# Reordering the layer-1 uses of the shared PSUM bank across the expert pipeline, and splitting the last expert's tail into column halves

A Trainium2 kernel in raw Bass, reviewed for correctness before it was run.

## The reference

~~~python
import numpy as np
import jax
import jax.numpy as jnp
def _softmax(x, axis=-1):
    return jax.nn.softmax(x, axis=axis)
def _gelu(x):
    return jax.nn.gelu(x, approximate=True)
def _silu(x):
    return jax.nn.silu(x)
def _sigmoid(x):
    return jax.nn.sigmoid(x)
def _layernorm(x, axis=-1, eps=1e-05):
    m = jnp.mean(x, axis=axis, keepdims=True)
    v = jnp.var(x, axis=axis, keepdims=True)
    return (x - m) / jnp.sqrt(v + eps)
def _scatter_add(tgt, idx, src, axis=0):
    return tgt.at[idx].add(src)
def _segment_sum(src, seg, n):
    return jax.ops.segment_sum(src, seg, n)
kernel_name = 'mk_recurrent_d2_jaxref_r8_e3209c'
def setup_inputs(seed: int=0):
    np.random.seed(seed)
    _w = jnp.asarray
    def _L0_attn_setup():
        import jax, jax.numpy as jnp
        import numpy as np
        import math
        DIM_EMB = 128
        DIM_QK = 128
        DIM_V = 128
        NORM_FACT = 1.0 / math.sqrt(DIM_EMB)
        key = jax.random.key(seed)
        k0, k1, k2, k3 = jax.random.split(key, 4)
        x = jax.random.normal(k0, (4, 512, DIM_EMB), dtype=jnp.float32)
        s = 1.0 / math.sqrt(DIM_EMB)
        Wq = jax.random.uniform(k1, (DIM_QK, DIM_EMB), jnp.float32, -s, s)
        Wk = jax.random.uniform(k2, (DIM_QK, DIM_EMB), jnp.float32, -s, s)
        Wv = jax.random.uniform(k3, (DIM_V, DIM_EMB), jnp.float32, -s, s)
        return {'x': x, 'Wq': Wq, 'Wk': Wk, 'Wv': Wv}
    _L0_attn_in = _L0_attn_setup()
    def _L0_ffn_setup():
        import jax, jax.numpy as jnp
        import numpy as np
        B, S, H, F, G = (8, 256, 128, 512, 128)
        EPS = 1e-05
        def _dequant(q, scales, g):
            K, N = q.shape
            w = (q.astype(jnp.float32) - 128.0).reshape(K // g, g, N) * scales[:, None, :]
            return w.reshape(K, N)
        key = jax.random.key(seed)
        ks = jax.random.split(key, 8)
        x = jax.random.normal(ks[0], (B, S, H), dtype=jnp.float32)
        ln_gamma = jnp.ones((H,), jnp.float32)
        ln_beta = jnp.zeros((H,), jnp.float32)
        fc1_q = jax.random.randint(ks[1], (H, F), 0, 32, dtype=jnp.int32)
        fc2_q = jax.random.randint(ks[2], (F, H), 0, 32, dtype=jnp.int32)
        fc1_scales = jax.random.uniform(ks[3], (H // G, F), jnp.float32) * 0.02 + 0.001
        fc2_scales = jax.random.uniform(ks[4], (F // G, H), jnp.float32) * 0.02 + 0.001
        fc1_bias = jax.random.normal(ks[5], (F,), jnp.float32) * 0.02
        fc2_bias = jax.random.normal(ks[6], (H,), jnp.float32) * 0.02
        return {'x': x, 'ln_gamma': ln_gamma, 'ln_beta': ln_beta, 'fc1_q': fc1_q, 'fc1_scales': fc1_scales, 'fc1_bias': fc1_bias, 'fc2_q': fc2_q, 'fc2_scales': fc2_scales, 'fc2_bias': fc2_bias}
    _L0_ffn_in = _L0_ffn_setup()
    def _L1_attn_setup():
        import jax, jax.numpy as jnp
        import numpy as np
        NUM_HEADS = 16
        key = jax.random.key(seed)
        k1, k2, k3 = jax.random.split(key, 3)
        S, B, E = (256, 4, 128)
        std = float(np.sqrt(2.0 / (E + E)))
        query = jax.random.normal(k1, (S, B, E), dtype=jnp.float32)
        in_proj_weight = jax.random.normal(k2, (3 * E, E), dtype=jnp.float32) * std
        in_proj_bias = jnp.zeros((3 * E,), dtype=jnp.float32)
        out_proj_weight = jax.random.normal(k3, (E, E), dtype=jnp.float32) * std
        out_proj_bias = jnp.zeros((E,), dtype=jnp.float32)
        return {'query': query, 'in_proj_weight': in_proj_weight, 'in_proj_bias': in_proj_bias, 'out_proj_weight': out_proj_weight, 'out_proj_bias': out_proj_bias}
    _L1_attn_in = _L1_attn_setup()
    def _L1_ffn_setup():
        import jax, jax.numpy as jnp
        import numpy as np
        B, S, H, E, I, K = (2, 256, 128, 8, 128, 2)
        ALPHA, LIMIT = (1.702, 7.0)
        key = jax.random.key(seed)
        ks = jax.random.split(key, 5)
        sc = 0.02
        return {'hidden_states': jax.random.normal(ks[0], (B, S, H), jnp.float32), 'router_weight': jax.random.normal(ks[1], (H, E), jnp.float32) * sc, 'gate_up_proj': jax.random.normal(ks[2], (E, H, 2 * I), jnp.float32) * sc, 'gate_up_proj_bias': jnp.zeros((E, 2 * I), jnp.float32), 'down_proj': jax.random.normal(ks[3], (E, I, H), jnp.float32) * sc, 'down_proj_bias': jnp.zeros((E, H), jnp.float32)}
    _L1_ffn_in = _L1_ffn_setup()
    _d = {'L0_attn_x': _L0_attn_in['x'], 'L0_attn_Wq': _L0_attn_in['Wq'], 'L0_attn_Wk': _L0_attn_in['Wk'], 'L0_attn_Wv': _L0_attn_in['Wv'], 'L0_ffn_ln_gamma': _L0_ffn_in['ln_gamma'], 'L0_ffn_ln_beta': _L0_ffn_in['ln_beta'], 'L0_ffn_fc1_q': _L0_ffn_in['fc1_q'], 'L0_ffn_fc1_scales': _L0_ffn_in['fc1_scales'], 'L0_ffn_fc1_bias': _L0_ffn_in['fc1_bias'], 'L0_ffn_fc2_q': _L0_ffn_in['fc2_q'], 'L0_ffn_fc2_scales': _L0_ffn_in['fc2_scales'], 'L0_ffn_fc2_bias': _L0_ffn_in['fc2_bias'], 'L1_attn_in_proj_weight': _L1_attn_in['in_proj_weight'], 'L1_attn_in_proj_bias': _L1_attn_in['in_proj_bias'], 'L1_attn_out_proj_weight': _L1_attn_in['out_proj_weight'], 'L1_attn_out_proj_bias': _L1_attn_in['out_proj_bias'], 'L1_ffn_router_weight': _L1_ffn_in['router_weight'], 'L1_ffn_gate_up_proj': _L1_ffn_in['gate_up_proj'], 'L1_ffn_gate_up_proj_bias': _L1_ffn_in['gate_up_proj_bias'], 'L1_ffn_down_proj': _L1_ffn_in['down_proj'], 'L1_ffn_down_proj_bias': _L1_ffn_in['down_proj_bias']}
    _x0 = _d['L0_attn_x']
    _d['L0_attn_x'] = jax.random.normal(jax.random.fold_in(jax.random.key(seed), 1), (2, 1024, 128), dtype=_x0.dtype)
    del _x0
    return _d
def reference(L0_attn_x, L0_attn_Wq, L0_attn_Wk, L0_attn_Wv, L0_ffn_ln_gamma, L0_ffn_ln_beta, L0_ffn_fc1_q, L0_ffn_fc1_scales, L0_ffn_fc1_bias, L0_ffn_fc2_q, L0_ffn_fc2_scales, L0_ffn_fc2_bias, L1_attn_in_proj_weight, L1_attn_in_proj_bias, L1_attn_out_proj_weight, L1_attn_out_proj_bias, L1_ffn_router_weight, L1_ffn_gate_up_proj, L1_ffn_gate_up_proj_bias, L1_ffn_down_proj, L1_ffn_down_proj_bias):
    def _L0_attn_ref(x, Wq, Wk, Wv):
        import jax, jax.numpy as jnp
        import numpy as np
        import math
        DIM_EMB = 128
        DIM_QK = 128
        DIM_V = 128
        NORM_FACT = 1.0 / math.sqrt(DIM_EMB)
        q = jnp.einsum('bne,de->bnd', x, Wq)
        k = jnp.einsum('bne,de->bnd', x, Wk)
        v = jnp.einsum('bne,de->bnd', x, Wv)
        logits = jnp.einsum('bnd,bmd->bnm', q, k)
        score = jax.nn.softmax(logits, axis=-1) * NORM_FACT
        att = jnp.einsum('bnm,bmv->bnv', score, v)
        return att
    def _L0_ffn_ref(x, ln_gamma, ln_beta, fc1_q, fc1_scales, fc1_bias, fc2_q, fc2_scales, fc2_bias):
        import jax, jax.numpy as jnp
        import numpy as np
        B, S, H, F, G = (8, 256, 128, 512, 128)
        EPS = 1e-05
        def _dequant(q, scales, g):
            K, N = q.shape
            w = (q.astype(jnp.float32) - 128.0).reshape(K // g, g, N) * scales[:, None, :]
            return w.reshape(K, N)
        residual = x
        mu = jnp.mean(x, axis=-1, keepdims=True)
        var = jnp.mean(jnp.square(x - mu), axis=-1, keepdims=True)
        h = (x - mu) * jax.lax.rsqrt(var + EPS) * ln_gamma + ln_beta
        hf = h.reshape(-1, H)
        w1 = _dequant(fc1_q, fc1_scales, G)
        y = hf @ w1 + fc1_bias
        y = jax.nn.silu(y)
        w2 = _dequant(fc2_q, fc2_scales, G)
        z = y @ w2 + fc2_bias
        return residual + 0.5 * z.reshape(residual.shape)
    def _L1_attn_ref(query, in_proj_weight, in_proj_bias, out_proj_weight, out_proj_bias):
        import jax, jax.numpy as jnp
        import numpy as np
        NUM_HEADS = 16
        S, B, E = query.shape
        H = NUM_HEADS
        hd = E // H
        scale = hd ** (-0.5)
        lin = jnp.einsum('sbe,fe->sbf', query, in_proj_weight) + in_proj_bias
        lin = lin.reshape(S, B * H, 3, hd)
        q = lin[:, :, 0, :]
        k = lin[:, :, 1, :]
        v = lin[:, :, 2, :]
        scores = jnp.einsum('sbd,tbd->bst', q, k) * scale
        attn = jax.nn.softmax(scores.astype(jnp.float32), axis=-1).astype(scores.dtype)
        ctx = jnp.einsum('bst,tbd->sbd', attn, v).reshape(S, B, E)
        out = jnp.einsum('sbe,fe->sbf', ctx, out_proj_weight) + out_proj_bias
        return out
    def _L1_ffn_ref(hidden_states, router_weight, gate_up_proj, gate_up_proj_bias, down_proj, down_proj_bias):
        import jax, jax.numpy as jnp
        import numpy as np
        B, S, H, E, I, K = (2, 256, 128, 8, 128, 2)
        ALPHA, LIMIT = (1.702, 7.0)
        Bt, St, Ht = hidden_states.shape
        x = hidden_states.reshape(-1, Ht)
        T = x.shape[0]
        logits = x @ router_weight
        top_vals, top_idx = jax.lax.top_k(logits, K)
        scores = jax.nn.softmax(top_vals, axis=-1)
        w = jnp.zeros((T, E), x.dtype).at[jnp.arange(T)[:, None], top_idx].set(scores)
        gu = jnp.einsum('th,ehf->tef', x, gate_up_proj) + gate_up_proj_bias
        gate = gu[..., ::2]
        up = gu[..., 1::2]
        gate = jnp.minimum(gate, LIMIT)
        up = jnp.clip(up, -LIMIT, LIMIT)
        glu = gate * jax.nn.sigmoid(gate * ALPHA)
        act = (up + 1.0) * glu
        down = jnp.einsum('tei,eih->teh', act, down_proj) + down_proj_bias
        out = jnp.einsum('te,teh->th', w, down)
        return out.reshape(Bt, St, Ht)
    x = L0_attn_x
    xn = _layernorm(x, axis=-1)
    s = _L0_attn_ref(xn, L0_attn_Wq, L0_attn_Wk, L0_attn_Wv)
    g = _silu(_L0_ffn_ref(xn, L0_ffn_ln_gamma, L0_ffn_ln_beta, L0_ffn_fc1_q, L0_ffn_fc1_scales, L0_ffn_fc1_bias, L0_ffn_fc2_q, L0_ffn_fc2_scales, L0_ffn_fc2_bias))
    x = x + s * g
    xn = _layernorm(x, axis=-1)
    s = _L1_attn_ref(xn, L1_attn_in_proj_weight, L1_attn_in_proj_bias, L1_attn_out_proj_weight, L1_attn_out_proj_bias)
    g = _silu(_L1_ffn_ref(xn, L1_ffn_router_weight, L1_ffn_gate_up_proj, L1_ffn_gate_up_proj_bias, L1_ffn_down_proj, L1_ffn_down_proj_bias))
    x = x + s * g
    return x
_drawn_inputs = setup_inputs
def setup_inputs(seed=0):
    import zlib
    import numpy as np
    out = dict(_drawn_inputs(seed))
    spreads = {'L0_ffn_ln_gamma': (1.0, 0.2),
     'L0_ffn_ln_beta': (0.0, 0.1),
     'L1_attn_in_proj_bias': (0.0, 0.8),
     'L1_attn_out_proj_bias': (0.0, 0.8),
     'L1_ffn_gate_up_proj_bias': (0.0, 0.8),
     'L1_ffn_down_proj_bias': (0.0, 0.317)}
    factors = {'L0_ffn_fc1_bias': 8.0,
     'L0_ffn_fc2_bias': 8.0,
     'L1_ffn_gate_up_proj': 8.0,
     'L1_ffn_down_proj': 7.788}
    for name, (base, spread) in spreads.items():
        noise = np.random.default_rng([zlib.crc32(name.encode()), seed]).standard_normal(out[name].shape)
        drawn = base * np.exp(spread * noise) if base else spread * noise
        out[name] = jnp.asarray(drawn.astype(out[name].dtype))
    for name, factor in factors.items():
        out[name] = (out[name] * factor).astype(out[name].dtype)
    return out
~~~

## The kernel before

This version passed the check below.

Parts that the change does not touch are left out, as marked.

~~~python
from contextlib import ExitStack
import concourse.bass as bass
from concourse import mybir
P = 128
TOKENS = 2048
TILES = TOKENS // P
BATCHES = 2
BT = TILES // BATCHES
KEYS = TOKENS // BATCHES
CHUNK = 512
CHUNKS = TOKENS // CHUNK
CT = CHUNK // P
FFN = 512
FB = FFN // P
EXPERTS = 8
HEADS = 16
HD = P // HEADS
EPS = 1e-5
NORM_FACT = float(P) ** -0.5
HEAD_SCALE = float(HD) ** -0.5
ZERO_POINT = 128.0
ALPHA, LIMIT = 1.702, 7.0
RSQRT_MAGIC = float(0x5F3759DF)
LOWEST = -3.0e38
GAMMA, BETA, FC1B, BQ, BV, BO, GB = 0, 1, 2, 6, 7, 8, 9
UB = GB + EXPERTS
VECS = UB + EXPERTS
WQ, WK, WVT = 0, 1, 2
IQ, IK, IV, OUT = 0, 1, 2, 3
F_ORDER = (1, 2, 3, 0)
BESIDE = 8
def build(nc, x, w0, w1s, vecs, q1, q2, s1, s2, b2, gup, down, db, out):
    f32, f16, i32 = mybir.dt.float32, mybir.dt.float16, mybir.dt.int32
    ALU = mybir.AluOpType
    ACT = mybir.ActivationFunctionType
    AX = mybir.AxisListType
# ... lines 37 to 40 left out
    with ctx:
        def sb(name, shape, dt=f32):
            return ctx.enter_context(nc.sbuf_tensor(name, shape, dt))
        def sem(name):
            return ctx.enter_context(nc.semaphore(name))
# ... lines 46 to 116 left out
        gup_lo = sb("gup_lo", [P, EXPERTS, 2, P], f16)
        down_sb = sb("down_sb", [P, EXPERTS, P])
        db_sb = sb("db_sb", [2 * EXPERTS, P])
        db_hi = sb("db_hi", [2 * EXPERTS, P], f16)
# ... lines 121 to 135 left out
        BE = [P, BT, EXPERTS]
# ... lines 137 to 140 left out
        w16 = sb("w16", [P, TILES, 2 * EXPERTS], f16)
        wT16 = sb("wT16", [2 * EXPERTS, TOKENS], f16)
        def pair(big, k):
            return big[:, k * 2 * CT:(k + 1) * 2 * CT, :].rearrange("p (j t) d -> p j (t d)", j=2)
        g_c, g_s = pair(gate0, 0), sb("g_s", [P, 2, CHUNK])
        u_b, u_c = pair(x_sb, 0), sb("u_c", [P, 2, CHUNK])
        glu, act32, actw = yT[:, 0:2, :], yT[:, 2:4, :], hT32
        o_sum = sb("o_sum", [P, CHUNK])
        o_th = sb("o_th", [P, CHUNK])
        gT = sb("gT", [P, CHUNK])
        prodT = sb("prodT", [P, CHUNK])
        S = [ctx.enter_context(nc.psum_tensor(f"S{i}", [P, 2 * CHUNK], f32)) for i in range(2)]
        T0, T1, O, X = (ctx.enter_context(nc.psum_tensor(n, [P, CHUNK], f32))[:, :]
                        for n in ("T0", "T1", "O", "X"))
        T = (T0, T1)
        SH = [S[0][:, 0:CHUNK], S[0][:, CHUNK:2 * CHUNK], S[1][:, 0:CHUNK], S[1][:, CHUNK:2 * CHUNK]]
        FC2_BANK = [SH[0]] * (CHUNKS - 1) + [X]
        USES = (
            (0, 3, "middle", "columns", 2, 0), (0, 4, "middle", "dk", 0, 0),
            (0, 5, "start", "q", 0, 0), (0, 5, "middle", "q", 0, 1),
            (0, 6, "start", "dv", 0, 0), (0, 6, "middle", "v1", 0, 0),
            (0, 7, "start", "columns", 3, 0), (0, 7, "middle", "headsum", 0, 0),
            (1, 0, "start", "dk", 1, 0), (1, 0, "middle", "router", 0, 0),
            (1, 1, "start", "headsum", 0, 1), (1, 1, "middle", "q", 1, 0),
            (1, 2, "start", "q", 1, 1), (1, 2, "middle", "out", 0, 0),
            (1, 3, "start", "v1", 1, 0), (1, 3, "middle", "dv", 1, 0),
            (1, 4, "start", "headsum", 1, 0), (1, 4, "middle", "headsum", 1, 1),
            (1, 5, "start", "out", 0, 1), (1, 5, "middle", "weights", 0, 0),
            (1, 6, "middle", "out", 1, 0), (1, 7, "start", "rows", 0, 0),
            (CHUNKS, 0, "start", "out", 1, 1))
        ADV_AT = {(1, 0): ((0, 0),), (1, 1): ((0, 1),), (1, 4): ((1, 0),), (1, 5): ((1, 1),)}
        SPLIT_AT = {(0, 6): ((0, 0), (0, 1)), (1, 2): ((1, 0),), (1, 3): ((1, 1),)}
        CTX_AT = {(1, 1): ((0, 0),), (1, 2): ((0, 1),), (1, 5): ((1, 0),), (1, 6): ((1, 1),)}
        SPLIT_ORDER = [u for at in SPLIT_AT.values() for u in at]
        ADV_ORDER, CTX_ORDER = ([u for at in table.values() for u in at]
                                            for table in (ADV_AT, CTX_AT))
        GROUPS = ((0, BT), (BT, BT + CT), (BT + CT, TILES))
        BY_DVE = ("router", "q", "weights")
        def uses_at(c, e, place):
            if not isinstance(c, int):
                return []
            return [(n, *u[3:]) for n, u in enumerate(USES) if u[:3] == (c, e, place)]
        def use_count(n):
            return sum(reads_until(n))
        def at(table, c, e):
            return table.get((c, e), ()) if isinstance(c, int) else ()
        def use_of(kind, j=0, s=0):
            return [u[3:] for u in USES].index((kind, j, s))
        def reads_until(n):
            kinds = [u[3] for u in USES[:n + 1] if u[3] not in ("columns", "rows")]
            dve = sum(k in BY_DVE for k in kinds)
            return len(kinds) - dve, dve
        def wait_read(engine, n):
            kind, j = USES[n][3:5]
            by_act, by_dve = reads_until(n)
            engine.wait_ge(*((x1t_lo, j + 1) if kind == "columns" else (x2_ready, 1) if kind == "rows" else
                             (use_dve, by_dve) if kind in BY_DVE else (use_act, by_act)))
        x_in = [sem(f"x_in{c}") for c in range(CHUNKS)]
        out_done = sem("out_done")
        dve_self, pool_self = sem("dve_self"), sem("pool_self")
        (w0_in, vecs_in, ffn1_in, ffn2_in, l1_in, stats0_ready, consts_ready, fc1_ready, fc1_hi_ready, fc1_lo_ready,
# ... lines 202 to 207 left out
         wt_done, wt_ready, use_done, use_act, use_dve, qk_hi_ready, qk_lo_ready, adv_ready, ctx_ready,
         gate_done, up_done, wb_done, down_done, gb_ready, gc_ready, gs_ready, ub_ready, uc_ready, glu_ready,
         act_ready, last_act_ready, actw_ready, sum_read, oth_ready, gt_ready, prod_ready, turned, x2_ready) = (
            sem(n) for n in (
                "w0_in vecs_in ffn1_in ffn2_in l1_in stats0_ready consts_ready fc1_ready fc1_hi_ready fc1_lo_ready "
# ... lines 213 to 218 left out
                "wt_done wt_ready use_done use_act use_dve qk_hi_ready qk_lo_ready adv_ready ctx_ready "
                "gate_done up_done wb_done down_done gb_ready gc_ready gs_ready ub_ready uc_ready glu_ready "
                "act_ready last_act_ready actw_ready sum_read oth_ready gt_ready prod_ready turned x2_ready").split())
        block = ctx.enter_context(nc.Block())
        def bc(ap, n):
# ... lines 224 to 228 left out
        HALVES = (slice(0, CHUNK // 2), slice(CHUNK // 2, CHUNK))
        def half_tiles(n):
            return slice(TILES - CT + n * CT // 2, TILES - CT + (n + 1) * CT // 2)
        def before(c, e, lag):
            return (c, e - lag) if e >= lag else (c - 1, e - lag + EXPERTS)
        def exists(c):
            return not isinstance(c, int) or c >= 0
# ... lines 236 to 258 left out
        def _(pool):
# ... lines 260 to 304 left out
            diagonal(sel16[:, :, :], -EXPERTS, [[-1, EXPERTS], [0, P]], 0.5)
            hs = headsum[:, :].rearrange("p (h d) -> p h d", d=HD)
            link(g.affine_select(out=hs, in_=hs, compare_op=ALU.is_ge, fill=0.0, base=0,
                                 pattern=[[-HD, HEADS], [0, HD]], channel_multiplier=1))
            link(g.affine_select(out=hs, in_=hs, compare_op=ALU.is_ge, fill=0.0, base=HD - 1,
                            pattern=[[HD, HEADS], [0, HD]], channel_multiplier=-1))
            pool.wait_ge(l1_in, 16 * 4)
            g.tensor_copy(headsum16[:, :], headsum[:, :])
            g.tensor_scalar(ub1[:, :], vecs_sb[:, UB:UB + EXPERTS], 1.0, None, ALU.add)
            g.tensor_scalar(bo_half[:, :], vecs_sb[:, BO:BO + 1], 0.5, None, ALU.mult)
            g.tensor_copy(db_hi[:, :], db_sb[:, :])
            link(g.tensor_copy(w1_hi[:, :], w1_sb[:, :]))
            link(g.tensor_tensor(w1_lo[:, :], w1_sb[:, :], w1_hi[:, :], ALU.subtract))
            for neg, w in ((wneg_hi, w1_hi), (wneg_lo, w1_lo)):
                g.tensor_scalar(neg[:, :], w[:, IK * P:(IV + 1) * P], -1.0, None, ALU.mult)
            g.tensor_tensor(db_lo[:, :], db_sb[:, :], db_hi[:, :], ALU.subtract).then_inc(l1w_ready, 1)
            pool.wait_ge(th3_ready, 1)
            link(g.tensor_scalar(th3[:, :], th3[:, :], 0.5, 0.5, ALU.mult, ALU.add))
            g.tensor_tensor(gate0[:, TILES - CT:TILES, :], tiles_of(u0[:, :]), tiles_of(th3[:, :]),
                            ALU.mult).then_inc(gate3_ready, 1)
            def residual(t, j):
                pool.wait_ge(o_read, t + 1)
                g.tensor_tensor(x1[:, ds(t, 1), :], sg0[:, j:j + 1, :], x_sb[:, ds(t, 1), :],
                                ALU.add).then_inc(x1_ready, 1)
            with pool.Fori(0, BT // 2) as half:
                for j in range(2):
# ... lines 331 to 334 left out
                    g.tensor_tensor(gup_lo[:, ds(t, 1), :, :], gup_sb[:, ds(t, 1), :, :],
                                    gup_hi[:, ds(t, 1), :, :], ALU.subtract).then_inc(l1w_ready, 1)
                    residual(t, j)
            def newton(b):
                r = slice(*GROUPS[b])
                pool.wait_ge(seed_ready, b + 1)
                src = seed[:, 0, r].bitcast(f32)
                for k in range(3):
                    if (b, k) == (0, 2):
                        residual(BT + 1, 1)
                    link(g.tensor_tensor(newt[:, 0, r], src, src, ALU.mult))
                    link(g.tensor_tensor(newt2[:, 0, r], newt[:, 0, r], half_a[:, 0, r], ALU.mult))
                    link(g.tensor_scalar(newt[:, 0, r], newt2[:, 0, r], 1.5, None, ALU.add))
                    link(g.tensor_tensor(rs1[:, r], newt[:, 0, r], src, ALU.mult))
                    src = rs1[:, r]
                link(g.tensor_tensor(newt[:, 0, r], mv1[:, r, 0], rs1[:, r], ALU.mult))
                g.tensor_scalar(x1_bias[:, r], newt[:, 0, r], -1.0, None, ALU.mult).then_inc(rs1_ready, 1)
            def norm(t0, t1):
                for t in range(t0, t1):
                    g.tensor_scalar(x1n[:, t, :], x1[:, t, :], mv1[:, t, 0:1], rs1[:, t:t + 1],
                                    ALU.subtract, ALU.mult).then_inc(x1n_pool, 1)
            residual(BT, 0)
            newton(0)
            norm(0, 2)
            residual(BT + 2, 0)
            norm(CT, CT + 2)
            for t in range(BT + 3, TILES):
                residual(t, t % 2)
                if t == TILES - 3:
                    newton(1)
                elif t == TILES - 2:
                    norm(BT, BT + 2)
            def product(c, e):
                n = EXPERTS * c + e
                pool.wait_ge(glu_ready, n + 1)
                if at_least(c, 1) or e >= 2:
                    pool.wait_ge(actw_ready, n - 1)
                g.tensor_tensor(act32[:, e % 2, :], u_c[:, e % 2, :], glu[:, e % 2, :],
                                ALU.mult).then_inc(act_ready, 1)
            def gate_rows(c):
                pool.wait_ge(gt_ready, c + 1)
                if at_least(c, 1):
                    pool.wait_ge(turned, c)
                g.tensor_tensor(prodT[:, :], gT[:, :], sT[:, chunk(c)], ALU.mult).then_inc(prod_ready, 1)
            def context(j, s):
                pool.wait_ge(adv_ready, ADV_ORDER.index((j, s)) + 1)
                pool.wait_ge(use_act, reads_until(use_of("v1", j))[0])
                g.tensor_tensor(ctxT[j][:, s, :], adv[j][:, s, :], v1T[:, j, :],
                                ALU.add).then_inc(ctx_ready, 1)
            def step(c, e):
                for j, s in at(CTX_AT, c, e):
                    context(j, s)
                if exists(before(c, e, 1)[0]):
                    product(*before(c, e, 1))
                for j, s in at(SPLIT_AT, c, e):
                    pool.wait_ge(qk_hi_ready, SPLIT_ORDER.index((j, s)) + 1)
                    g.tensor_tensor(qk_lo[:, j, s, :], qk[j][:, s, :], qk_hi[:, j, s, :],
                                    ALU.subtract).then_inc(qk_lo_ready, 1)
            for e in range(EXPERTS):
                step(0, e)
                if e == 3:
                    newton(2)
                elif e == 4:
                    norm(BT + CT, BT + CT + 2)
            for e in range(EXPERTS):
                if e == 4:
                    pool.wait_ge(use_act, reads_until(use_of("out", 0, 0))[0])
                    gate_rows(0)
                step(1, e)
            with pool.Fori(2, CHUNKS) as c:
                for e in range(EXPERTS):
                    if e == 4:
                        gate_rows(c - 1)
                    step(c, e)
        @block.scalar
        def _(act):
            a = nc.scalar
            act.dma_start(w0_sb[:, :, :], w0).then_inc(w0_in, 16)
            act.dma_start(vecs_sb[:, :], vecs).then_inc(vecs_in, 16)
# ... lines 414 to 420 left out
            def second_norm(c):
                act.wait_ge(scales_ready, 1 if c == 0 else 3)
                for t in range(c * CT, (c + 1) * CT):
                    ins = a.activation(hz[:, t, :], x_sb[:, t, :], ACT.Identity,
# ... lines 425 to 449 left out
            for c in range(CHUNKS):
                for i, f in enumerate(F_ORDER):
                    act.wait_ge(fc1_done, FB * c + i + 1)
                    a.activation(yT[:, f, :], SH[f], ACT.Silu,
# ... lines 454 to 474 left out
            def layer1_columns(c):
                act.wait_ge(x1t_done, c + 1)
                a.copy(x1T_hi[:, chunk(c)], X).then_inc(x1t_hi, 1)
            def gap_exp(b):
                act.wait_ge(gap_ready, b + 1)
                a.activation(e_gap[:, :], gap[:, :], ACT.Exp).then_inc(egap_ready, 1)
# ... lines 481 to 525 left out
            def finish(c):
                act.wait_ge(down_done, EXPERTS * (c + 1))
                if at_least(c, 1):
                    act.wait_ge(gt_ready, c)
                a.copy(o_sum[:, :], O).then_inc(sum_read, 1)
                act.wait_ge(sum_read, c + 1)
                a.activation(o_th[:, :], o_sum[:, :], ACT.Tanh, scale=0.5).then_inc(oth_ready, 1)
            def pair_attention(c, e, place):
                for n, kind, j, s in uses_at(c, e, place):
                    if kind == "columns":
                        layer1_columns(j)
                    if kind in BY_DVE or kind in ("columns", "rows"):
                        continue
                    act.wait_ge(use_done, use_count(n))
                    if kind == "dk":
                        ins = a.copy(dkT[:, j, :], X)
                    elif kind == "dv":
                        ins = a.activation(dvT[:, j, :], X, ACT.Copy, scale=0.5)
                    elif kind == "v1":
                        ins = a.activation(v1T[:, j, :], X, ACT.Identity, bias=vecs_sb[:, BV:BV + 1])
                    elif kind == "headsum":
                        ins = a.activation(th[j][:, s, :], X, ACT.Tanh, scale=0.5 * HEAD_SCALE)
                    else:
                        ins = a.activation(sT[:, chunk(j + 2 * s)], X, ACT.Identity,
                                           bias=bo_half[:, :], scale=0.5)
                    ins.then_inc(use_act, 1)
            def step(c, e):
                pair_attention(c, e, "start")
                gate_bias(c, e)
                if exists(before(c, e, 1)[0]):
                    gate_tanh(*before(c, e, 1))
                up_bias(c, e)
                pair_attention(c, e, "middle")
                for j, s in at(SPLIT_AT, c, e):
                    act.wait_ge(use_dve, reads_until(use_of("q", j, s))[1])
                    a.copy(qk_hi[:, j, s, :], qk[j][:, s, :]).then_inc(qk_hi_ready, 1)
                if at_least(c, 1) and e == 2:
                    finish(c - 1)
            gate_bias(0, 0)
            gap_exp(0)
            up_bias(0, 0)
            norm(1, BT + 2, BT + CT)
            for e in range(1, EXPERTS):
                step(0, e)
                if e == 5:
                    norm(2, BT + CT + 2, TILES)
            for e in range(EXPERTS):
                step(1, e)
                if e == 3:
                    gap_exp(1)
            with act.Fori(2, CHUNKS) as c:
                for e in range(EXPERTS):
                    step(c, e)
            gate_tanh(CHUNKS - 1, EXPERTS - 1)
            pair_attention(CHUNKS, 0, "start")
            act.wait_ge(down_done, EXPERTS * CHUNKS)
            act.wait_ge(gt_ready, CHUNKS - 1)
            a.activation(o_th[:, :], O, ACT.Tanh, scale=0.5).then_inc(oth_ready, 1)
        @block.vector
        def _(dve):
            v = nc.vector
            n_self = [0]
            def link(ins):
                n_self[0] += 1
                ins.then_inc(dve_self, 1)
                dve.wait_ge(dve_self, n_self[0])
            def rsqrt_seed(a_, at):
                at = (slice(None), *at)
                v.tensor_scalar(half_a[at], a_, -0.5, None, ALU.mult)
                link(v.tensor_scalar(seed[at], a_.bitcast(i32), 1, None, ALU.logical_shift_right))
                return v.tensor_scalar(seed[at], seed[at], -1.0, RSQRT_MAGIC, ALU.mult, ALU.add)
            v.memset(scratch_dve[:, 0:1], 0.0).then_inc(k_lo_ready, 1)
            v.memset(scratch_dve[:, 1:2], 0.0).then_inc(v_lo_ready, 1)
            v.memset(scratch_dve[:, 2:3], 0.0).then_inc(gate0_ready, 1)
            def row_statistics(t):
                dve.wait_ge(x_in[t // CT], 16)
                return v.bn_stats(stats[:, t, :], x_sb[:, t, :])
            def both_scales(t0, t1, beside=()):
                r, beside = slice(t0, t1), iter(beside)
                def between():
                    for t in beside:
                        row_statistics(t).then_inc(stats0_ready, 1)
                        break
                for t in range(t0, t1):
                    ins = v.bn_aggr(mv[:, t, :], stats[:, t, :])
                link(ins)
                link(v.tensor_scalar(rs_arg[:, 0, r], mv[:, r, 1], EPS, None, ALU.add))
                link(v.scalar_tensor_tensor(rs_arg[:, 1, r], rs_arg[:, 0, r], EPS, mv[:, r, 1],
                                            ALU.mult, ALU.add))
# ... lines 615 to 693 left out
            def row_max(t, j):
                dve.wait_ge(s_done, t + 1)
                v.tensor_reduce(neg_max[:, ds(t, 1)], S[1 - j][:, :], AX.X, ALU.max,
                                negate=True).then_inc(max_ready, 1)
            def split_lo(t, j):
                dve.wait_ge(exp_done, t + 1)
# ... lines 700 to 738 left out
            def top(first_or_second):
# ... lines 740 to 748 left out
                if one_hot is first:
                    link(v.scalar_tensor_tensor(l2, first[:, :, :], LOWEST, lg, ALU.mult, ALU.add))
                else:
                    v.tensor_tensor(gap[:, :], top2[:, :], top1[:, :], ALU.subtract).then_inc(gap_ready, 1)
            def weights_of_two(b):
                dve.wait_ge(egap_ready, b + 1)
                link(v.tensor_scalar(wden[:, :], e_gap[:, :], 1.0, None, ALU.add))
                link(v.reciprocal(wtop1[:, :], wden[:, :]))
                link(v.tensor_tensor(wtop2[:, :], wtop1[:, :], e_gap[:, :], ALU.mult))
# ... lines 758 to 778 left out
                body(t, t % 2)
            def clip_gate(c, e):
                n = EXPERTS * c + e
                dve.wait_ge(gb_ready, n + 1)
                v.tensor_scalar(g_c[:, e % 2, :], g_c[:, e % 2, :], LIMIT, None,
                                ALU.min).then_inc(gc_ready, 1)
            def clip_up(c, e):
                n = EXPERTS * c + e
                dve.wait_ge(ub_ready, n + 1)
                if at_least(c, 1) or e >= 2:
                    dve.wait_ge(act_ready, n - 1)
                v.tensor_scalar(u_c[:, e % 2, :], u_b[:, e % 2, :], LIMIT + 1.0, 1.0 - LIMIT,
                                ALU.min, ALU.max).then_inc(uc_ready, 1)
            def gated(c, e):
                n = EXPERTS * c + e
                dve.wait_ge(gs_ready, n + 1)
                v.scalar_tensor_tensor(glu[:, e % 2, :], g_s[:, e % 2, :], 1.0, g_c[:, e % 2, :],
                                       ALU.add, ALU.mult).then_inc(glu_ready, 1)
            def weigh(c, e, by_pool=True):
                n = EXPERTS * c + e
                if by_pool:
                    dve.wait_ge(act_ready, n + 1)
                dve.wait_ge(wb_done, n + 1)
                if at_least(c, 1) or e >= 2:
                    dve.wait_ge(down_done, n - 1)
                v.tensor_tensor(actw[:, e % 2, :], act32[:, e % 2, :], T[e % 2],
                                ALU.mult).then_inc(actw_ready, 1)
            def gate_columns(c):
                dve.wait_ge(oth_ready, c + 1)
                if at_least(c, 1):
                    dve.wait_ge(prod_ready, c)
                v.scalar_tensor_tensor(gT[:, :], o_th[:, :], 1.0, o_sum[:, :], ALU.add, ALU.mult)\
                    .then_inc(gt_ready, 1)
            def last_rows(c):
                dve.wait_ge(turned, c + 1)
                r = ds(c * CT, CT)
                v.tensor_tensor(x1[:, r, :], tiles_of(X), x1[:, r, :], ALU.add).then_inc(x2_ready, 1)
            def pair_attention(c, e, place):
                for n, kind, j, s in uses_at(c, e, place):
                    if kind == "columns":
                        layer1_columns(j)
                    elif kind == "rows":
                        last_rows(0)
                    if kind not in BY_DVE:
                        continue
                    dve.wait_ge(use_done, use_count(n))
                    if kind == "router":
                        read_logits(use_dve)
                    elif kind == "weights":
                        v.tensor_copy(wT16[:, KEYS:2 * KEYS], X[0:2 * EXPERTS, :].bitcast(f16))\
                            .then_inc(use_dve, 1)
                    else:
                        dve.wait_ge(use_act, reads_until(use_of("dk", j))[0])
                        v.scalar_tensor_tensor(qk[j][:, s, :], X, vecs_sb[:, BQ:BQ + 1], dkT[:, j, :],
                                               ALU.add, ALU.mult).then_inc(use_dve, 1)
            def attend(j, s):
                for kind in (("headsum", j, s), ("dv", j)):
                    dve.wait_ge(use_act, reads_until(use_of(*kind))[0])
                v.scalar_tensor_tensor(adv[j][:, s, :], th[j][:, s, :], 1.0, dvT[:, j, :],
                                       ALU.add, ALU.mult).then_inc(adv_ready, 1)
            def step(c, e):
                pair_attention(c, e, "start")
                clip_gate(c, e)
                if exists(before(c, e, 1)[0]):
                    clip_up(*before(c, e, 1))
                    gated(*before(c, e, 1))
                pair_attention(c, e, "middle")
                if exists(before(c, e, 2)[0]):
                    weigh(*before(c, e, 2))
                for j, s in at(ADV_AT, c, e):
                    attend(j, s)
                if at_least(c, 1) and e == 3:
# ... lines 851 to 864 left out
            for e in range(1, EXPERTS):
                step(0, e)
                if e == 1:
                    dve.wait_ge(wt_done, 1)
# ... lines 869 to 871 left out
                if e == 3:
                    statistics(TILES - 1)
                    layer1_scale(2)
            for e in range(EXPERTS):
                step(1, e)
                if e == 2:
                    dve.wait_ge(use_dve, reads_until(use_of("router"))[1])
                    top(0)
                elif e == 3:
                    top(1)
                elif e == 4:
                    weights_of_two(1)
            with dve.Fori(2, CHUNKS) as c:
                for e in range(EXPERTS):
                    step(c, e)
            last = (CHUNKS - 1, EXPERTS - 1)
            clip_up(*last)
            gated(*last)
            dve.wait_ge(glu_ready, EXPERTS * CHUNKS)
            slot = (EXPERTS - 1) % 2
            dve.wait_ge(actw_ready, EXPERTS * CHUNKS - 2)
            v.tensor_tensor(act32[:, slot, :], u_c[:, slot, :], glu[:, slot, :],
                            ALU.mult).then_inc(last_act_ready, 1)
            weigh(CHUNKS - 1, EXPERTS - 2)
            dve.wait_ge(last_act_ready, 1)
            weigh(*last, by_pool=False)
            dve.wait_ge(prod_ready, CHUNKS - 1)
            dve.wait_ge(turned, CHUNKS - 1)
            dve.wait_ge(oth_ready, CHUNKS)
            for h in HALVES:
                link(v.scalar_tensor_tensor(gT[:, h], o_th[:, h], 1.0, O[:, h], ALU.add, ALU.mult))
                v.tensor_tensor(prodT[:, h], gT[:, h], sT[:, CHUNK * (CHUNKS - 1) + h.start:
                                                          CHUNK * (CHUNKS - 1) + h.stop],
                                ALU.mult).then_inc(prod_ready, 1)
            for n, h in enumerate(HALVES):
                dve.wait_ge(turned, CHUNKS + n)
                r = half_tiles(n)
                v.tensor_tensor(x1[:, r, :], tiles_of((X, T1)[n][:, h]), x1[:, r, :],
                                ALU.add).then_inc(x2_ready, 1)
        @block.tensor
        def _(pe):
            mm = nc.tensor.matmul
            def three(o, l_hi, l_lo, r_hi, r_lo):
                mm(o, l_hi, r_hi, start=True, stop=False)
                mm(o, l_hi, r_lo, start=False, stop=False)
                return mm(o, l_lo, r_hi, start=False, stop=True)
            def turn_tiles(bank, src, first):
                for k in range(CT):
                    ins = nc.tensor.transpose(bank[:, k * P:(k + 1) * P], src[:, first + k, :], ident[:, :])
                return ins
            pe.wait_ge(w0_in, 16)
            mm(SH[0][:, 0:P], w0_sb[:, WK, :], w0_sb[:, WQ, :], start=True, stop=True).then_inc(A_ready, 1)
            def columns(c):
                pe.wait_ge(xn_ready, CT * (c + 1))
                if c:
# ... lines 927 to 943 left out
            def fc1(c):
                pe.wait_ge(h_lo_ready, c + 1)
                for i, f in enumerate(F_ORDER):
                    w = slice(f * P, (f + 1) * P)
                    pe.wait_ge(y_ready, FB * c + i + 1)
# ... lines 949 to 952 left out
            def fc2(c, bank):
                pe.wait_ge(y_ready, FB * (c + 2))
                for k in range(CT):
                    for f in range(FB):
                        ins = mm(bank[:, k * P:(k + 1) * P], yT[:, f, k * P:(k + 1) * P], fc2_w[:, f, :],
                                 start=(f == 0), stop=(f == FB - 1))
                ins.then_inc(fc2_done, 1)
# ... lines 960 to 1071 left out
            def spread(c, e):
                n = EXPERTS * c + e
                if isinstance(c, int) and n >= 2:
                    pe.wait_ge(actw_ready, n - 1)
                mm(T[e % 2], sel16[:, e, :], wT16[:, chunk(c)], start=True, stop=True).then_inc(wb_done, 1)
            def down_side(c, e):
                n = EXPERTS * c + e
                if e == 0:
                    if at_least(c, 1):
                        pe.wait_ge(sum_read, c)
                    else:
                        pe.wait_ge(o_read, TILES)
                pe.wait_ge(actw_ready, n + 1)
                mm(O, down_sb[:, e, :], actw[:, e % 2, :], start=(e == 0),
                   stop=(e == EXPERTS - 1)).then_inc(down_done, 1)
                if e == 0:
                    mm(O, db_hi[:, :], wT16[:, chunk(c)], start=False, stop=False)
                    mm(O, db_lo[:, :], wT16[:, chunk(c)], start=False, stop=False)
            def turn_back(c):
# ... lines 1091 to 1096 left out
                ins.then_inc(turned, 1)
            def proj(i, c, start=True, stop=True, neg=False):
                w = slice(i * P, (i + 1) * P) if not neg else slice((i - IK) * P, (i - IK + 1) * P)
                w_hi, w_lo = (wneg_hi, wneg_lo) if neg else (w1_hi, w1_lo)
                mm(X, w_hi[:, w], x1T_hi[:, chunk(c)], start=start, stop=False)
                mm(X, w_hi[:, w], x1T_lo[:, chunk(c)], start=False, stop=False)
                return mm(X, w_lo[:, w], x1T_hi[:, chunk(c)], start=False, stop=stop)
            def pair_attention(c, e, place):
                for n, kind, j, s in uses_at(c, e, place):
                    if c == CHUNKS:
                        pe.wait_ge(x2_ready, CHUNKS - 1)
                    elif n:
                        wait_read(pe, n - 1)
                    else:
                        pe.wait_ge(logits_read, 1)
                    if kind == "columns":
                        layer1_columns(j)
                        continue
                    if kind == "rows":
                        turn_back(0)
                        continue
                    if kind == "router":
                        ins = router(1)
                    elif kind == "weights":
                        pe.wait_ge(w16_ready, 2)
                        ins = weight_columns(X, 1)
                    elif kind in ("dk", "dv"):
                        i = IK if kind == "dk" else IV
                        proj(i, j, stop=False)
                        ins = proj(i, 2 + j, start=False, neg=True)
                    elif kind == "v1":
                        ins = proj(IV, 2 + j)
                    elif kind == "q":
                        ins = proj(IQ, j + 2 * s)
                    elif kind == "headsum":
                        pe.wait_ge(qk_lo_ready, SPLIT_ORDER.index((j, s)) + 1)
                        mm(X, headsum16[:, :], qk_hi[:, j, s, :], start=True, stop=False)
                        ins = mm(X, headsum16[:, :], qk_lo[:, j, s, :], start=False, stop=True)
                    else:
                        pe.wait_ge(ctx_ready, CTX_ORDER.index((j, s)) + 1)
                        ins = mm(X, w1_sb[:, OUT * P:OUT * P + P], ctxT[j][:, s, :], start=True,
                                 stop=True)
                    ins.then_inc(use_done, 1)
            def step(c, e):
                pair_attention(c, e, "start")
                up_side(c, e)
                pair_attention(c, e, "middle")
                if exists(before(c, e, 3)[0]):
                    down_side(*before(c, e, 3))
                if exists(before(c, e, 1)[0]):
                    spread(*before(c, e, 1))
            pe.wait_ge(exp_done, TILES)
            up_side(0, 0)
            up_side(0, 1)
            up_side(0, 2)
            weighted(TILES - 1, 1, 1)
            up_side(0, 3)
            pe.wait_ge(w16_ready, 1)
            weight_columns(T0, 0).then_inc(wt_done, 1)
            pair_attention(0, 3, "middle")
            pe.wait_ge(wt_ready, 1)
            spread(0, 0)
            spread(0, 1)
            up_side(0, 4)
            down_side(0, 0)
            spread(0, 2)
            pair_attention(0, 4, "middle")
            down_side(0, 1)
            spread(0, 3)
            for e in range(5, EXPERTS):
                step(0, e)
            for e in range(EXPERTS):
                step(1, e)
            with pe.Fori(2, CHUNKS) as c:
                for e in range(EXPERTS):
                    step(c, e)
                    if e == 5:
                        turn_back(c - 1)
            spread(CHUNKS - 1, EXPERTS - 1)
            pair_attention(CHUNKS, 0, "start")
            for e in range(EXPERTS - 3, EXPERTS):
                down_side(CHUNKS - 1, e)
            by_act, _ = reads_until(len(USES) - 1)
            pe.wait_ge(use_act, by_act)
            for n, h in enumerate(HALVES):
                pe.wait_ge(prod_ready, CHUNKS + n)
                for k in range(h.start, h.stop, P):
                    ins = nc.tensor.transpose((X, T1)[n][:, k:k + P], prodT[:, k:k + P], ident[:, :])
                ins.then_inc(turned, 1)
def kernel(**inputs):
    import numpy as np
    import concourse.bacc as bacc
    from concourse.bass_utils import run_bass_kernel_spmd
    a = {k: np.asarray(v) for k, v in inputs.items()}
    in_w = a["L1_attn_in_proj_weight"].reshape(HEADS, 3, HD, P).transpose(1, 0, 2, 3).reshape(3, P, P)
    in_b = a["L1_attn_in_proj_bias"].reshape(HEADS, 3, HD).transpose(1, 0, 2).reshape(3, P)
    gup = a["L1_ffn_gate_up_proj"].reshape(EXPERTS, P, P, 2).transpose(1, 0, 3, 2)
    gub = a["L1_ffn_gate_up_proj_bias"].reshape(EXPERTS, P, 2)
    arrays = {
        "x": a["L0_attn_x"].reshape(TOKENS, P),
        "w0": np.stack([a["L0_attn_Wq"], a["L0_attn_Wk"], a["L0_attn_Wv"].T], axis=1),
# ... lines 1198 to 1210 left out
    }
    nc = bacc.Bacc("TRN2", target_bir_lowering=False, num_devices=1)
    arrays = {k: np.ascontiguousarray(v) for k, v in arrays.items()}
    args = [nc.dram_tensor(k, v.shape, mybir.dt.from_np(v.dtype), kind="ExternalInput").ap()
            for k, v in arrays.items()]
    out = nc.dram_tensor("out", (TOKENS, P), mybir.dt.float32, kind="ExternalOutput").ap()
# ... lines 1217 to 1220 left out
~~~

## The change

The layer-1 attention products share PSUM bank `X` with the expert loop, and the `USES` table fixes when each one runs. The change moves several uses between the start and middle slots, with matching moves in `ADV_AT`, `SPLIT_AT` and `CTX_AT`, so that engines wait less for one another. It also delays the last Pool residual and moves the second `gap_exp` inside an expert step. At the end, the last expert's product, weighting and down projection run in two column halves, so TensorE can start on the first half while VectorE works on the second.

~~~diff
--- before.py
+++ after.py
@@ -155,23 +155,23 @@
         T = (T0, T1)
         SH = [S[0][:, 0:CHUNK], S[0][:, CHUNK:2 * CHUNK], S[1][:, 0:CHUNK], S[1][:, CHUNK:2 * CHUNK]]
         FC2_BANK = [SH[0]] * (CHUNKS - 1) + [X]
         USES = (
-            (0, 3, "middle", "columns", 2, 0), (0, 4, "middle", "dk", 0, 0),
-            (0, 5, "start", "q", 0, 0), (0, 5, "middle", "q", 0, 1),
-            (0, 6, "start", "dv", 0, 0), (0, 6, "middle", "v1", 0, 0),
+            (0, 3, "start", "columns", 2, 0), (0, 4, "middle", "dk", 0, 0),
+            (0, 5, "start", "q", 0, 0), (0, 5, "middle", "v1", 0, 0),
+            (0, 6, "start", "q", 0, 1), (0, 6, "middle", "dv", 0, 0),
             (0, 7, "start", "columns", 3, 0), (0, 7, "middle", "headsum", 0, 0),
             (1, 0, "start", "dk", 1, 0), (1, 0, "middle", "router", 0, 0),
-            (1, 1, "start", "headsum", 0, 1), (1, 1, "middle", "q", 1, 0),
+            (1, 1, "start", "q", 1, 0), (1, 1, "middle", "headsum", 0, 1),
             (1, 2, "start", "q", 1, 1), (1, 2, "middle", "out", 0, 0),
             (1, 3, "start", "v1", 1, 0), (1, 3, "middle", "dv", 1, 0),
             (1, 4, "start", "headsum", 1, 0), (1, 4, "middle", "headsum", 1, 1),
-            (1, 5, "start", "out", 0, 1), (1, 5, "middle", "weights", 0, 0),
-            (1, 6, "middle", "out", 1, 0), (1, 7, "start", "rows", 0, 0),
+            (1, 5, "middle", "out", 0, 1), (1, 6, "start", "out", 1, 0),
+ (1, 6, "middle", "weights", 0, 0), (1, 7, "middle", "rows", 0, 0),
             (CHUNKS, 0, "start", "out", 1, 1))
-        ADV_AT = {(1, 0): ((0, 0),), (1, 1): ((0, 1),), (1, 4): ((1, 0),), (1, 5): ((1, 1),)}
-        SPLIT_AT = {(0, 6): ((0, 0), (0, 1)), (1, 2): ((1, 0),), (1, 3): ((1, 1),)}
-        CTX_AT = {(1, 1): ((0, 0),), (1, 2): ((0, 1),), (1, 5): ((1, 0),), (1, 6): ((1, 1),)}
+        ADV_AT = {(1, 0): ((0, 0),), (1, 2): ((0, 1),), (1, 4): ((1, 0),), (1, 5): ((1, 1),)}
+        SPLIT_AT = {(0, 6): ((0, 0),), (0, 7): ((0, 1),), (1, 2): ((1, 0),), (1, 3): ((1, 1),)}
+        CTX_AT = {(1, 1): ((0, 0),), (1, 3): ((0, 1),), (1, 5): ((1, 0),), (1, 6): ((1, 1),)}
         SPLIT_ORDER = [u for at in SPLIT_AT.values() for u in at]
         ADV_ORDER, CTX_ORDER = ([u for at in table.values() for u in at]
                                             for table in (ADV_AT, CTX_AT))
         GROUPS = ((0, BT), (BT, BT + CT), (BT + CT, TILES))
@@ -357,9 +357,9 @@
             newton(0)
             norm(0, 2)
             residual(BT + 2, 0)
             norm(CT, CT + 2)
-            for t in range(BT + 3, TILES):
+            for t in range(BT + 3, TILES - 1):
                 residual(t, t % 2)
                 if t == TILES - 3:
                     newton(1)
                 elif t == TILES - 2:
@@ -391,9 +391,11 @@
                     g.tensor_tensor(qk_lo[:, j, s, :], qk[j][:, s, :], qk_hi[:, j, s, :],
                                     ALU.subtract).then_inc(qk_lo_ready, 1)
             for e in range(EXPERTS):
                 step(0, e)
-                if e == 3:
+                if e == 1:
+                    residual(TILES - 1, 1)
+                elif e == 3:
                     newton(2)
                 elif e == 4:
                     norm(BT + CT, BT + CT + 2)
             for e in range(EXPERTS):
@@ -548,10 +550,12 @@
                     else:
                         ins = a.activation(sT[:, chunk(j + 2 * s)], X, ACT.Identity,
                                            bias=bo_half[:, :], scale=0.5)
                     ins.then_inc(use_act, 1)
-            def step(c, e):
+            def step(c, e, beside=None):
                 pair_attention(c, e, "start")
+                if beside:
+                    beside()
                 gate_bias(c, e)
                 if exists(before(c, e, 1)[0]):
                     gate_tanh(*before(c, e, 1))
                 up_bias(c, e)
@@ -569,11 +573,9 @@
                 step(0, e)
                 if e == 5:
                     norm(2, BT + CT + 2, TILES)
             for e in range(EXPERTS):
-                step(1, e)
-                if e == 3:
-                    gap_exp(1)
+                step(1, e, beside=(lambda: gap_exp(1)) if e == 4 else None)
             with act.Fori(2, CHUNKS) as c:
                 for e in range(EXPERTS):
                     step(c, e)
             gate_tanh(CHUNKS - 1, EXPERTS - 1)
@@ -793,12 +795,11 @@
                 n = EXPERTS * c + e
                 dve.wait_ge(gs_ready, n + 1)
                 v.scalar_tensor_tensor(glu[:, e % 2, :], g_s[:, e % 2, :], 1.0, g_c[:, e % 2, :],
                                        ALU.add, ALU.mult).then_inc(glu_ready, 1)
-            def weigh(c, e, by_pool=True):
+            def weigh(c, e):
                 n = EXPERTS * c + e
-                if by_pool:
-                    dve.wait_ge(act_ready, n + 1)
+                dve.wait_ge(act_ready, n + 1)
                 dve.wait_ge(wb_done, n + 1)
                 if at_least(c, 1) or e >= 2:
                     dve.wait_ge(down_done, n - 1)
                 v.tensor_tensor(actw[:, e % 2, :], act32[:, e % 2, :], T[e % 2],
@@ -886,16 +887,21 @@
                     step(c, e)
             last = (CHUNKS - 1, EXPERTS - 1)
             clip_up(*last)
             gated(*last)
+            weigh(CHUNKS - 1, EXPERTS - 2)
             dve.wait_ge(glu_ready, EXPERTS * CHUNKS)
             slot = (EXPERTS - 1) % 2
             dve.wait_ge(actw_ready, EXPERTS * CHUNKS - 2)
-            v.tensor_tensor(act32[:, slot, :], u_c[:, slot, :], glu[:, slot, :],
-                            ALU.mult).then_inc(last_act_ready, 1)
-            weigh(CHUNKS - 1, EXPERTS - 2)
-            dve.wait_ge(last_act_ready, 1)
-            weigh(*last, by_pool=False)
+            for h in HALVES:
+                v.tensor_tensor(act32[:, slot, h], u_c[:, slot, h], glu[:, slot, h],
+                                ALU.mult).then_inc(last_act_ready, 1)
+            dve.wait_ge(wb_done, EXPERTS * CHUNKS)
+            dve.wait_ge(down_done, EXPERTS * CHUNKS - 2)
+            for n, h in enumerate(HALVES):
+                dve.wait_ge(last_act_ready, n + 1)
+                v.tensor_tensor(actw[:, slot, h], act32[:, slot, h], T[slot][:, h],
+                                ALU.mult).then_inc(actw_ready, 1)
             dve.wait_ge(prod_ready, CHUNKS - 1)
             dve.wait_ge(turned, CHUNKS - 1)
             dve.wait_ge(oth_ready, CHUNKS)
             for h in HALVES:
@@ -1152,9 +1158,9 @@
             weighted(TILES - 1, 1, 1)
             up_side(0, 3)
             pe.wait_ge(w16_ready, 1)
             weight_columns(T0, 0).then_inc(wt_done, 1)
-            pair_attention(0, 3, "middle")
+            pair_attention(0, 3, "start")
             pe.wait_ge(wt_ready, 1)
             spread(0, 0)
             spread(0, 1)
             up_side(0, 4)
@@ -1171,12 +1177,17 @@
                 for e in range(EXPERTS):
                     step(c, e)
                     if e == 5:
                         turn_back(c - 1)
+            pair_attention(CHUNKS, 0, "start")
             spread(CHUNKS - 1, EXPERTS - 1)
-            pair_attention(CHUNKS, 0, "start")
-            for e in range(EXPERTS - 3, EXPERTS):
+            for e in (EXPERTS - 3, EXPERTS - 2):
                 down_side(CHUNKS - 1, e)
+            for n, h in enumerate(HALVES):
+                pe.wait_ge(actw_ready, EXPERTS * CHUNKS + n)
+                ins = mm(O[:, h], down_sb[:, EXPERTS - 1, :], actw[:, (EXPERTS - 1) % 2, h],
+                         start=False, stop=(n == 1))
+            ins.then_inc(down_done, 1)
             by_act, _ = reads_until(len(USES) - 1)
             pe.wait_ge(use_act, by_act)
             for n, h in enumerate(HALVES):
                 pe.wait_ge(prod_ready, CHUNKS + n)
~~~

## The check

The check is the build for the chip, then a run in the instruction-level simulator with its race detector on. The run must end, and the outputs must be finite and agree with the reference within bounds. The ways it can end:

A. it passes
B. a data race: two accesses to the same memory (SBUF, PSUM or DRAM) that nothing orders, a PSUM bank conflict among them
C. a semaphore race: a wait that different increments can meet, or an increment or clear that is not ordered with a wait and can change what the wait sees
D. deadlock or hang: instructions wait on each other for ever, whether the build finds the cycle, the simulator stops, or the run times out
E. NaN or inf turns up in an output or on the way
F. wrong values: finite, but they differ from the reference by more than the check allows
G. a read of memory that was never written or still holds another tile's data, or an access out of bounds
H. the build refuses the kernel: no space, an operand or instruction that the hardware rules do not allow, or a check of the builder such as low-precision accumulation
I. the chip stops the program with an error

## The review, before the run

**Bank `X`, order of uses.** All three engines walk `USES` in table order, with "start" before "middle". TensorE calls `pair_attention(0, 3, "start")` explicitly, so `columns 2` is not lost. The list still holds each q, headsum and out for (0,0) to (1,1), and dk, dv and v1 for both j, so every `use_of` resolves.

ACT counts become dk0=1, v1_0=2, dv0=3, hs00=4, dk1=5, hs01=6, out00=7, v1_1=8, dv1=9, hs10=10, hs11=11, out01=12, out10=13, out11=14. DVE counts become q00=1, q01=2, router=3, q10=4, q11=5, weights=6. Each use after the first waits for the previous reader through `wait_read(pe, n - 1)`. The last one waits for `x2_ready` 3, which the chunk-2 rows supply inside the loop.

**Deadlock, first chunk.**
- ACT and DVE now meet `columns 2` at the start of (0,3). TensorE issues it after `up_side(0, 3)`, which should need only expert 1's banks back, and does not wait for `x1t_lo` until dk0. No cycle.
- hs00 at (0,7) needs `qk_lo_ready` 1, from the split at (0,6).
- hs01 at (1,1) needs 2, from the split at (0,7). ACT reaches that split after reading hs00.

**Deadlock, second chunk.**
- out00 needs `ctx_ready` 1: attend at (1,0), context at (1,1).
- out01 at (1,5) needs 2: attend at (1,2), context at (1,3).
- out10 at (1,6) needs 3: context at (1,5).
- weights at (1,6) needs `w16_ready` 2, produced after DVE step (1,4). That needs `gap_exp(1)`, now in ACT step (1,4), which waits only for `top(1)` after DVE step (1,3).

**Lost transitive orders.**
- `spread(2, 0)` reads the second half of `wT16`. TensorE has waited for `use_dve` 6 at `rows`, so the copy is ordered.
- `gate_rows(1)` reads `sT` chunk 1. TensorE waited for `use_act` 13 before `weights`, then turned the rows, and Pool waits for `turned` 1. The chain survives.
- `gate_rows(0)` keeps its explicit wait, at 7.

**Residual 15.** `residual(TILES - 1, 1)` now follows `product(0, 0)`, which needs only `glu_ready` 1 from DVE step (0,1). Its shown consumer is `statistics(TILES - 1)` after DVE step (0,3). `u_b` covers only tiles 0 to 7 of `x_sb`, so tile 15 is intact. The shortened Pool loop still reaches t = 13 and 14 for `newton(1)` and `norm(BT, BT + 2)`.

**Tail counts.**
- `weigh(3, 6)` brings `actw_ready` to 31 and the halves bring 32 and 33. TensorE waits for `EXPERTS * CHUNKS + n`, which is 32 and 33.
- `down_done` reaches 30 and 31, then 32 from the second half alone; ACT waits for 32.
- Slot 1 of `act32` is free after `actw_ready` 30, and slot 1 of `actw` after `down_done` 30. `T1` is ready at `wb_done` 32.
- `last_act_ready` gets two increments and is waited for at 1 and 2, all on VectorE.
- TensorE runs out11 before `spread(3, 7)`. Its `x2_ready` 3 wait depends on DVE loop work, which needs no later spread.

**PSUM accumulation.** The half matmuls write `O[:, h]` with `start=False`. The Trainium skill's PSUM page says such a matmul adds wherever the written bit is set. Expert 0's `start=True` set it over all 512 columns, and nothing restarts a group in `O` before the end. Only the second half carries `stop=True`; the same page says that flag has no observable effect on hardware. ACT and DVE read `O` only after both halves.

**Numerics and shapes.** The same products are summed in the same order per column. The 256-column slices are legal and already used on `O` and `T1`.

**Least trusted place.** The half-width accumulation into `O` with a single `stop`, if a tool tracks open groups by column. After that come the omitted definitions of `qk`, `th`, `adv`, `v1T` and `dvT`, where an alias could make the earlier v1 or later split unsafe. The visible per-j, per-s orders give no sign of one.

A 86%, B 5%, C 1%, D 3%, E 0.5%, F 2%, G 1%, H 1%, I 0.5%.

Forecast: A

## The result

The version passed the check.

## Which parts matter

Each of these was run through the same check:

- the change without its part at lines 573 to 800 (from `step(1, e)`) of the kernel before: passed the check
- the change without its part at lines 1156 to 1179 (from `pair_attention(0, 3, "middle")`) of the kernel before: deadlocked ("DeadlockException: Deadlock detected! / simulate(): machine quiescent with 43 timeline(s) still parked — deadlock: /   core 0 I-1532: parked on SemWait { wait: SyncWait { sync_type: semaphore, id: 163, ant_name: Some("x1t_hi"), wait_mode: sem_ge_imm, wait_value: Some(3), wait_reg: None }, receive_overhead_ns: 7 }")

## Why

**The hand-unrolled start on TensorE.** The `USES` entry for `columns 2` moved to `(0, 3, "start", ...)`. ACT and VectorE reach it through `step(0, 3)`. TensorE's first steps are written out by hand, so its call had to become `pair_attention(0, 3, "start")`.

The run without the part at lines 1156 to 1179 decides this. There TensorE calls `pair_attention(0, 3, "middle")`, `uses_at` returns an empty list, and the tiles of chunk 2 are never turned. In code order, TensorE passes that call and next meets dk0 at `(0, 4, "middle")`, where `wait_read(pe, n - 1)` asks for `x1t_lo` 3.

ACT in `step(0, 3)` runs `act.wait_ge(x1t_done, c + 1)`, which is 3, before the copy that increments `x1t_hi`. The tool shows a wait for `x1t_hi` 3 that is never met. So the producer went past its slot, and the waits that depend on it cannot be met. The printed line names no engine; that the waiter is VectorE's side of `layer1_columns` is an inference, since that body is left out.

**Order on bank `X`.** The use counts come from the table: `use_count(n)` for TensorE's output and `reads_until(n)` for the reads that `use_act` and `use_dve` count. Moving entries therefore moves these counts at once; the waits on `logits_read`, `w16_ready` and, for the last use, `x2_ready` have fixed values. What the table cannot fix is an engine that visits a slot under another name, which is the slip above.

**Companion tables.**
- q01 is read by VectorE at the start of (0,6), and its split is now at (0,7). hs01 waits for `qk_lo_ready` 2 at (1,1), so the split comes first.
- `attend(0, 1)` moved to (1,2) and `context(0, 1)` to (1,3). out01 at (1,5) waits for `ctx_ready` 2.
- Moving hs01 ahead of the (0,7) split in TensorE's order could have made a cycle (not run).

**Orders carried by a chain.** TensorE waits for `use_dve` 6 before `rows`, so the second half of `wT16` is written before `spread(2, 0)`. It waits for `use_act` 13 before `weights` and then turns the rows. Pool's `gate_rows(1)` waits for `turned` 1, so `sT` chunk 1 is ready.

**The column halves at the end.** `weigh(CHUNKS - 1, EXPERTS - 2)` brings `actw_ready` to 31, and the halves bring 32 and 33. TensorE waits for `EXPERTS * CHUNKS + n`, which is the same two values. `ins.then_inc(down_done, 1)` follows the second half only, so `down_done` ends at 32, which ACT waits for. An increment on each half would have let ACT's wait pass after the first (not run). `start=False` keeps the sums that expert 0 began over all 512 columns.

VectorE and TensorE had to change together. The old `down_side` for the last expert waits for `actw_ready` 32, which now covers half 0 only, yet reads all 512 columns. That mismatch was also in the part left out, but the run stopped earlier, so its effect is not shown.

**`gap_exp(1)` and `by_pool`.** The run without the part at lines 573 to 800 passed. The new place of `gap_exp(1)` and the shorter `weigh` are not needed for correctness. Either place of `gap_exp(1)` comes after VectorE's `top(1)` can run and before `weights_of_two(1)` needs `egap_ready` 2.

**Not settled.** The table moves, the later `residual(TILES - 1, 1)` and the VectorE tail were not left out singly. Their safety rests on the passing run and on the counts above.

## On a chip

The simulator pass does not show how the engines overlap in real time on banks `X`, `O` and `T1`. The Trainium skill's page "PSUM — Partial Sum Buffer" says the chip does not arbitrate such collisions, so a chip run relies on the semaphore orders in the code. No chip run is shown.

## The review in hindsight

The forecast was right. The deciding step was "TensorE calls `pair_attention(0, 3, "start")` explicitly, so `columns 2` is not lost." The run with that part left out deadlocked with a wait for `x1t_hi` 3 unmet, which is what losing `columns 2` gives. The tail counts, with `actw_ready` at 32 and 33 and `down_done` at 32, also agree with a run that ended and matched the reference.

The review named the half-width accumulation into `O` as the place of least trust, in case a tool tracks open groups by column. The rule it cited is about the chip and could not settle that; the passing run shows that the check accepted the single `stop`. The hand-written opening of TensorE, which must repeat the table's slot name, was checked and found right, but was not listed among the places of least trust. It is in the part a run showed to be essential.

## What to carry to other kernels

When a schedule table is edited, list every place that visits a slot by a literal name, above all hand-unrolled openings and endings. Counts derived from the table adjust themselves, but orders that held through a chain of waits must be traced again, and an engine that asks for the emptied old slot finds nothing, skips its work without an error, and can leave the others waiting. When one producing step is split into halves, recount the increments and check that the consumer waits for each half it reads.
